# A change to a kernel

A Trainium2 kernel in Tile. Each change is traced through the code before it is run; then its result is given, and at the end why.

## The inputs

The reference program's inputs, by name, type and shape:

~~~text
x: float32 [3125, 256]
src: int32 [103125]
dst: int32 [103125]
L0_gnn_W_rel: float32 [256, 512]
L0_gnn_b_rel: float32 [512]
L0_gnn_W_root: float32 [256, 512]
L0_gnn_W_ih: float32 [2048, 512]
L0_gnn_W_hh: float32 [2048, 512]
L0_gnn_b_ih: float32 [2048]
L0_gnn_b_hh: float32 [2048]
L0_gnn_W_fc: float32 [512, 256]
L0_gnn_b_fc: float32 [256]
L0_mix_kln_weight: float32 [8, 1, 32]
L0_mix_kln_bias: float32 [8, 1, 32]
L0_mix_vln_weight: float32 [8, 1, 32]
L0_mix_vln_bias: float32 [8, 1, 32]
L0_ffn_Wr: float32 [256, 8]
L0_ffn_br: float32 [8]
L0_ffn_ln_g: float32 [8, 256]
L0_ffn_ln_b: float32 [8, 256]
L0_ffn_W1: float32 [8, 256, 1024]
L0_ffn_b1: float32 [8, 1024]
L0_ffn_W2: float32 [8, 1024, 256]
L0_ffn_b2: float32 [8, 256]
~~~

## The kernel

This version passes the check below.

~~~python
from contextlib import ExitStack
import concourse.bass as bass
import concourse.tile as tile
from concourse import mybir
from concourse.bass import ds
from concourse.masks import make_identity
from concourse._compat import with_exitstack
F32 = mybir.dt.float32
I32 = mybir.dt.int32
BF16 = mybir.dt.bfloat16
F32R = mybir.dt.float32r
AF = mybir.ActivationFunctionType
OP = mybir.AluOpType
AX = mybir.AxisListType
N = 3125
C = 256
P = 126
T = 25
LAST = N - (T - 1) * P
NP = T * P
TQ = 4
KC = C // 128
HEADS = 8
HC = C // HEADS
DH = 512
KH = DH // 128
NE = 8
HID = 1024
KF = HID // 128
LN_EPS = 1e-5
MIX_EPS = 1e-5
D = 6
NG = NP // D
GQ = 5
GP = NG // GQ
G = 8
GE = 256
GH = GE // 128
DT = D * T
BANK = 3
BATCH = 3
AC = 252
FAR = 1 << 20
MAGIC = 12582912.0
NONE = 3e38
@with_exitstack
def gps_layer(
    ctx: ExitStack,
    tc: tile.TileContext,
    n_edges: int,
    x, src, dst,
    W_rel, b_rel, W_root, W_ihT, b_ih, b_hh, W_fc, b_fc,
    kln_w, kln_b, vln_w, vln_b,
    Wr, br, ln_g, ln_b, W1, b1, W2, b2,
    out,
):
    nc = tc.nc
    NCP = src.shape[1]
    ROWS = -(-(NP + 128) // 128) * 128
    const = ctx.enter_context(tc.tile_pool(name="const", bufs=1))
    main = ctx.enter_context(tc.tile_pool(name="main", bufs=1))
    gw = ctx.enter_context(tc.tile_pool(name="gw", bufs=1))
    stat = ctx.enter_context(tc.tile_pool(name="stat", bufs=4))
    psum = ctx.enter_context(tc.tile_pool(name="psum", bufs=1, space=bass.MemoryType.PSUM))
    dram = ctx.enter_context(tc.tile_pool(name="dram", bufs=1, space=bass.MemoryType.DRAM))
    def ps_tr():
        return psum.tile([128, 512], F32, tag="tr", name="ps_tr", bufs=2)
    def ps_mm():
        return psum.tile([128, 512], F32, tag="mm", name="ps_mm", bufs=3)
    def ps_o():
        return psum.tile([128, 512], F32, tag="o", name="ps_o", bufs=3)
    def rows_of(vec, n, parts):
        return bass.AP(tensor=vec.tensor, offset=vec.offset, ap=[[0, parts], [1, n]])
    xn_dram = dram.tile([NP, C], F32, name="xn_dram")
    agg_dram = dram.tile([ROWS, C], F32, name="agg_dram")
    src_dram = dram.tile([NCP + GH, 128], F32, name="src_dram")
    dst_dram = dram.tile([NCP + GH, 128], F32, name="dst_dram")
    xT = main.tile([128, KC, NP], F32, name="xT")
    aggT = main.tile([128, KC, NP], F32, name="aggT")
    def tiles_of(ap, t0, t1):
        return ap[t0 * P:t1 * P, :].rearrange("(t p) c -> p t c", p=P)
    def load_nodes(to):
        nc.vector.memset(to[:, T - 1, :], 0.0)
        for t in range(0, T - 1, 6):
            nc.sync.dma_start(to[:, t:t + 6, :], tiles_of(x, t, t + 6))
        nc.sync.dma_start(to[:LAST, T - 1, :], x[(T - 1) * P:N, :])
    edges = ctx.enter_context(ExitStack())
    ep = edges.enter_context(tc.tile_pool(name="edges", bufs=1))
    rowT = ep.tile([128, NG, GH], BF16, name="rowT")
    keyT = ep.tile([128, NG, GH], BF16, name="keyT")
    hi = ep.tile([P, T, C], F32R, name="hi")
    lo = ep.tile([P, T, C], F32R, name="lo")
    normed = ExitStack()
    xn = normed.enter_context(tc.tile_pool(name="norm", bufs=1)).tile([P, T, C], F32, name="xn")
    found = ExitStack()
    sp = found.enter_context(tc.tile_pool(name="find", bufs=1))
    flat = ExitStack()
    qp = flat.enter_context(tc.tile_pool(name="flat", bufs=1))
    raw = qp.tile([128, 2, NCP], I32, name="raw")
    nc.scalar.dma_start(raw[:, 0, :], dst)
    nc.scalar.dma_start(raw[:, 1, :], src)
    behind = qp.tile([128, NCP], I32, name="behind")
    nc.vector.memset(behind[96:, :], FAR)
    nc.scalar.dma_start(behind[:127, :], dst[1:, :])
    nc.scalar.dma_start(behind[127:, :NCP - 1], dst[0:1, 1:])
    firsts = sp.tile([GP, NCP], I32, name="firsts")
    nc.scalar.dma_start(firsts, dst[0:1, :].to_broadcast([GP, NCP]))
    load_nodes(xn)
    ident = const.tile([128, 128], F32, name="ident")
    make_identity(nc, ident)
    cols = const.tile([128, 128], F32, name="cols")
    nc.gpsimd.iota(cols, pattern=[[1, 128]], base=0, channel_multiplier=0,
                   allow_small_or_imprecise_dtypes=True)
    part = const.tile([128, 1], F32, name="part")
    nc.gpsimd.iota(part, pattern=[[0, 1]], base=0, channel_multiplier=1,
                   allow_small_or_imprecise_dtypes=True)
    ones = const.tile([128, 128], F32, name="ones")
    nc.vector.memset(ones, 1.0)
    eps = const.tile([128, 1], F32, name="eps")
    nc.vector.memset(eps, LN_EPS)
    def layernorm(dst_ap, src_ap):
        st = stat.tile([P, 6], F32, name="bn")
        nc.vector.bn_stats(st, src_ap)
        mv = stat.tile([P, 2], F32, name="mv")
        nc.vector.bn_aggr(mv, st)
        sd = stat.tile([P, 1], F32, name="sd")
        nc.scalar.activation(sd, mv[:, 1:2], AF.Sqrt, bias=eps[:P])
        rs = stat.tile([P, 1], F32, name="rs")
        nc.vector.reciprocal(rs, sd)
        nc.vector.tensor_scalar(dst_ap, src_ap, mv[:, 0:1], rs, op0=OP.subtract, op1=OP.mult)
    def transposed(dst_ap, srcs):
        pt = ps_tr()
        for i, s in enumerate(srcs):
            nc.tensor.transpose(pt[:, i * P:(i + 1) * P], s, ident[:P, :P])
        nc.vector.tensor_copy(dst_ap, pt[:, :len(srcs) * P])
    kvbd = const.tile([128, KC, 128], F32, name="kvbd")
    total_i = const.tile([128, 1], I32, name="total_i")
    def find():
        for i, to in ((0, dst_dram), (1, src_dram)):
            ends = qp.tile([128, NCP], F32, name="ends", bufs=2)
            nc.vector.tensor_copy(ends, raw[:, i, :])
            rows = qp.tile([128, NCP // 128 + 1, 128], F32, name="rows", bufs=2)
            nr = -(-NCP // 128)
            for r in range(0, nr, 4):
                pt = ps_tr()
                m = min(4, nr - r)
                for j in range(m):
                    w = min(128, NCP - 128 * (r + j))
                    nc.tensor.transpose(pt[:w, 128 * j:128 * j + 128],
                                        ends[:, 128 * (r + j):128 * (r + j) + w], ident)
                w = min(128, NCP - 128 * (r + m - 1))
                if w == 128:
                    nc.scalar.copy(rows[:, r:r + m, :].rearrange("p r e -> p (r e)"),
                                   pt[:, :m * 128])
                else:
                    nc.scalar.copy(rows[:, r:r + m - 1, :].rearrange("p r e -> p (r e)"),
                                   pt[:, :(m - 1) * 128])
                    nc.scalar.copy(rows[:w, r + m - 1, :], pt[:w, (m - 1) * 128:m * 128])
            nf = NCP // 128
            nc.scalar.dma_start(to[:nf * 128, :].rearrange("(r p) e -> p r e", p=128),
                                rows[:, :nf, :])
            if NCP % 128:
                nc.scalar.dma_start(to[nf * 128:NCP, :], rows[:NCP % 128, nf, :])
            tail = qp.tile([GH, 128], F32, name=f"tail{i}")
            nc.vector.memset(tail, float(FAR) if i == 0 else 0.0)
            nc.scalar.dma_start(to[NCP:, :], tail)
        wrong = const.tile([128, 2], F32, name="wrong")
        order = qp.tile([128, NCP], F32, name="order")
        nc.vector.tensor_tensor(order, raw[:, 0, :], behind, OP.is_gt)
        nc.vector.tensor_reduce(wrong[:, 0:1], order, AX.X, OP.add)
        flat.close()
        gp = found.enter_context(tc.tile_pool(name="groups", bufs=1))
        limit = sp.tile([GP, GQ], F32, name="limit")
        nc.gpsimd.iota(limit, pattern=[[D * GP, GQ]], base=0, channel_multiplier=D,
                       allow_small_or_imprecise_dtypes=True)
        below = sp.tile([GP, GQ], F32, name="below")
        scr = sp.tile([GP, NCP], F32, name="scr")
        for q in range(GQ):
            nc.vector.tensor_scalar(scr, firsts, limit[:, q:q + 1], None, op0=OP.is_lt, op1=OP.add,
                                    accum_out=below[:, q:q + 1])
        at = sp.tile([GP, GQ], F32, name="at")
        nc.vector.tensor_scalar(at, below, -1.0, 0.0, op0=OP.add, op1=OP.max)
        at_i = sp.tile([GP, GQ], I32, name="at_i")
        nc.vector.tensor_copy(at_i, at)
        near = gp.tile([GP, GQ, 128], F32, name="near")
        for q in range(GQ):
            nc.gpsimd.indirect_dma_start(
                out=near[:, q, :], out_offset=None, in_=dst_dram[:, :],
                in_offset=bass.IndirectOffsetOnAxis(ap=at_i[:, q:q + 1], axis=0))
        yield
        for q in range(GQ):
            nc.vector.tensor_scalar(scr[:, :128], near[:, q, :], limit[:, q:q + 1], None,
                                    op0=OP.is_lt, op1=OP.add, accum_out=below[:, q:q + 1])
        begin_i = sp.tile([GP, GQ], I32, name="begin_i")
        nc.vector.scalar_tensor_tensor(begin_i, at, 128.0, below, op0=OP.mult, op1=OP.add)
        g_src = gp.tile([GP, GQ, GE], F32, name="g_src")
        key = gp.tile([GP, GQ, GE], F32, name="key")
        for q in range(GQ):
            for to, of in ((key, dst_dram), (g_src, src_dram)):
                nc.gpsimd.indirect_dma_start(
                    out=to[:, q, :], out_offset=None, in_=of.rearrange("n (e o) -> (n e) o", o=1),
                    in_offset=bass.IndirectOffsetOnAxis(ap=begin_i[:, q:q + 1], axis=0))
        yield
        st_ = gp.tile([GP, GQ, GE], F32, name="st_")
        full = gp.tile([128, GQ], F32, name="full")
        nc.vector.memset(full, 0.0)
        for q in range(GQ):
            nc.vector.tensor_scalar(key[:, q, :], key[:, q, :], limit[:, q:q + 1], None,
                                    op0=OP.subtract)
        nc.vector.tensor_scalar(full[:GP], key[:, :, GE - 1], D - 0.5, None, op0=OP.is_lt)
        nc.vector.tensor_scalar(st_, g_src, -(P - 1) / 2.0, 1.0 / P, op0=OP.add, op1=OP.mult)
        nc.vector.tensor_scalar(st_, st_, MAGIC, MAGIC, op0=OP.add, op1=OP.subtract)
        nc.vector.scalar_tensor_tensor(g_src, st_, -float(P), g_src, op0=OP.mult, op1=OP.add)
        nc.vector.scalar_tensor_tensor(key, key, float(T), st_, op0=OP.mult, op1=OP.add)
        nc.vector.tensor_reduce(wrong[:, 1:2], full, AX.X, OP.add)
        pw = ps_tr()
        nc.tensor.matmul(pw[:, :2], ones, wrong, start=True, stop=True)
        total_f = const.tile([128, 1], F32, name="total_f")
        nc.vector.tensor_reduce(total_f, pw[:, :2], AX.X, OP.add)
        nc.vector.tensor_copy(total_i, total_f)
        off = const.tile([128, 1], F32, name="off")
        nc.vector.tensor_scalar(off, total_f, 1.0, float(FAR), op0=OP.min, op1=OP.mult)
        nc.vector.tensor_scalar(key, key, off[:GP], None, op0=OP.add)
        for of, to in ((g_src, rowT), (key, keyT)):
            for q in range(GQ):
                pt = ps_tr()
                for h in range(GH):
                    nc.tensor.transpose(pt[:, h * GP:(h + 1) * GP], of[:, q, h * 128:h * 128 + 128],
                                        ident[:GP, :GP])
                nc.vector.tensor_copy(to[:, q * GP:(q + 1) * GP, :],
                                      pt[:, :GH * GP].rearrange("p (h g) -> p g h", h=GH))
        found.close()
    steps = find()
    next(steps)
    nc.gpsimd.memset(aggT, 0.0)
    for t in range(T):
        layernorm(xn[:, t, :], xn[:, t, :])
        nc.scalar.copy(hi[:, t, :], xn[:, t, :])
        nc.vector.tensor_tensor(lo[:, t, :], xn[:, t, :], hi[:, t, :], OP.subtract)
        if t == 10:
            next(steps)
        if t % 5 == 4:
            nc.sync.dma_start(tiles_of(xn_dram, t - 4, t + 1), xn[:, t - 4:t + 1, :])
        if t % TQ == TQ - 1 or t == T - 1:
            t0 = t - t % TQ
            for k in range(KC):
                transposed(xT[:, k, t0 * P:(t + 1) * P],
                           [xn[:, u, 128 * k:128 * k + 128] for u in range(t0, t + 1)])
    for _ in steps:
        pass
    with normed:
        with tc.tile_pool(name="mix", bufs=2) as mp:
            TB = 5
            pkv = [ps_o() for _ in range(KC)]
            for b in range(T // TB):
                s = slice(TB * b, TB * b + TB)
                q = xn[:, s, :].rearrange("p t (h c) -> p (t h) c", c=HC)
                nh = TB * HEADS
                mean = stat.tile([P, nh], F32, name="hmean", bufs=2)
                nc.vector.tensor_reduce(mean, q, AX.X, OP.add)
                nc.vector.tensor_scalar(mean, mean, 1.0 / HC, None, op0=OP.mult)
                d = mp.tile([P, nh, HC], F32, name="d")
                nc.vector.tensor_tensor(d, q, mean[:, :, None].to_broadcast([P, nh, HC]),
                                        OP.subtract)
                sq = mp.tile([P, nh, HC], F32, name="sq", bufs=1)
                nc.scalar.activation(sq, d, AF.Square)
                std = stat.tile([P, nh], F32, name="hstd", bufs=2)
                nc.vector.tensor_reduce(std, sq, AX.X, OP.add)
                nc.scalar.activation(std, std, AF.Sqrt, scale=1.0 / (HC - 1))
                nc.vector.tensor_scalar(std, std, MIX_EPS, None, op0=OP.add)
                nc.vector.reciprocal(std, std)
                dn = mp.tile([P, TB, KC, 132], F32, name="dn")
                nc.gpsimd.memset(dn[:, :, :, 128:], 1.0)
                for h in range(KC):
                    nc.vector.tensor_tensor(
                        dn[:, :, h, :128].rearrange("p t (h c) -> p t h c", c=HC),
                        d.rearrange("p (t k h) c -> p t k h c", t=TB, k=KC)[:, :, h],
                        std.rearrange("p (t k h) -> p t k h", t=TB, k=KC)[:, :, h, :, None]
                        .to_broadcast([P, TB, HEADS // KC, HC]), OP.mult)
                for i in range(TB):
                    t = TB * b + i
                    n = P if t < T - 1 else LAST
                    for h in range(KC):
                        nc.tensor.matmul(pkv[h][:, :132], dn[:n, i, h, :128], dn[:n, i, h, :],
                                         start=(t == 0), stop=(t == T - 1))
            wcol = mp.tile([128, 2, KC], F32, name="wcol", bufs=1)
            for i, ap in enumerate((kln_w, kln_b)):
                nc.sync.dma_start(wcol[:, i, :], ap.rearrange("(k p) -> p k", p=128))
            wrow = mp.tile([128, 2, KC, 128], F32, name="wrow", bufs=1)
            for i, ap in enumerate((vln_w, vln_b)):
                nc.sync.dma_start(wrow[:, i].rearrange("p k c -> p (k c)"), rows_of(ap, C, 128))
            heads = mp.tile([128, 128], F32, name="heads", bufs=1)
            nc.vector.memset(heads, 0.0)
            for i in range(128 // HC):
                nc.vector.memset(heads[i * HC:(i + 1) * HC, i * HC:(i + 1) * HC], 1.0 / N)
            for h in range(KC):
                S = mp.tile([128, 132], F32, name="S")
                nc.vector.tensor_copy(S, pkv[h][:, :132])
                kw, kb = wcol[:, 0, h:h + 1], wcol[:, 1, h:h + 1]
                vw, vb = wrow[:, 0, h, :], wrow[:, 1, h, :]
                pt = ps_tr()
                nc.tensor.transpose(pt[:, :128], S[:, 128:129].to_broadcast([128, 128]), ident)
                kn = mp.tile([128, 128], F32, name="kn")
                nc.vector.tensor_scalar(kn, S[:, :128], kw, None, op0=OP.mult)
                nc.vector.scalar_tensor_tensor(kn, pt[:, :128], kb, kn, op0=OP.mult, op1=OP.add)
                k1 = mp.tile([128, 1], F32, name="k1")
                nc.vector.tensor_scalar(k1, kb, float(N), None, op0=OP.mult)
                nc.vector.scalar_tensor_tensor(k1, S[:, 128:129], kw, k1, op0=OP.mult, op1=OP.add)
                nc.vector.tensor_tensor(kn, kn, vw, OP.mult)
                nc.vector.scalar_tensor_tensor(kn, vb, k1, kn, op0=OP.mult, op1=OP.add)
                nc.vector.tensor_tensor(kn, kn, heads, OP.mult)
                nc.vector.tensor_tensor(kvbd[:, h, :], kn, ident, OP.add)
    total = nc.values_load(total_i[0:1, 0:1], min_val=0, max_val=128 * NCP + NG)
    with tc.If(total > 0):
        with tc.tile_pool(name="any", bufs=1) as ap_:
            zero = ap_.tile([128, C], F32, name="zero")
            nc.vector.memset(zero, 0.0)
            for i in range(ROWS // 128):
                nc.sync.dma_start(agg_dram[128 * i:128 * i + 128, :], zero)
            before = ap_.tile([128, 128], F32, name="before")
            nc.vector.tensor_scalar(before, cols, part, None, op0=OP.is_lt)
            spare = ap_.tile([128, 1], F32, name="spare")
            nc.vector.tensor_scalar(spare, part, float(NP), None, op0=OP.add)
            with tc.For_i(0, NCP, 1) as g:
                ge = ap_.tile([128, 2], I32, name="ge")
                nc.sync.dma_start(ge[:, 0:1], src[:, ds(g, 1)])
                nc.sync.dma_start(ge[:, 1:2], dst[:, ds(g, 1)])
                gd = ap_.tile([128, 1], F32, name="gd")
                nc.vector.tensor_copy(gd, ge[:, 1:2])
                real = ap_.tile([128, 1], F32, name="real")
                nc.vector.tensor_scalar(real, gd, float(N), None, op0=OP.is_lt)
                xg = ap_.tile([128, C], F32, name="xg")
                nc.gpsimd.indirect_dma_start(
                    out=xg, out_offset=None, in_=xn_dram[:, :],
                    in_offset=bass.IndirectOffsetOnAxis(ap=ge[:, 0:1], axis=0))
                pt = ps_tr()
                nc.tensor.transpose(pt[:, :128], gd.to_broadcast([128, 128]), ident)
                same = ap_.tile([128, 128], F32, name="same")
                nc.vector.tensor_scalar(same, pt[:, :128], gd, None, op0=OP.is_equal)
                po = ps_o()
                nc.tensor.matmul(po[:, :C], same, xg, start=True, stop=True)
                sums = ap_.tile([128, C], F32, name="sums")
                nc.scalar.copy(sums, po[:, :C])
                scr2 = ap_.tile([128, 128], F32, name="scr2")
                rank = ap_.tile([128, 1], F32, name="rank")
                nc.vector.scalar_tensor_tensor(scr2, same, 1.0, before, op0=OP.mult,
                                               op1=OP.mult, accum_out=rank)
                first = ap_.tile([128, 1], F32, name="first")
                nc.vector.scalar_tensor_tensor(first, rank, 0.0, real, op0=OP.is_equal, op1=OP.mult)
                to = ap_.tile([128, 1], F32, name="to")
                nc.vector.tensor_tensor(to, gd, spare, OP.subtract)
                nc.vector.tensor_tensor(to, to, first, OP.mult)
                to_i = ap_.tile([128, 1], I32, name="to_i")
                nc.vector.tensor_tensor(to_i, to, spare, OP.add)
                nc.gpsimd.indirect_dma_start(
                    out=agg_dram[:, :], out_offset=bass.IndirectOffsetOnAxis(ap=to_i, axis=0),
                    in_=sums, in_offset=None, compute_op=OP.add)
            for t0 in range(0, T, TQ):
                ts = range(t0, min(T, t0 + TQ))
                ag = ap_.tile([P, TQ, C], F32, name="ag")
                nc.sync.dma_start(ag[:, :len(ts), :], tiles_of(agg_dram, t0, t0 + len(ts)))
                for k in range(KC):
                    transposed(aggT[:, k, t0 * P:(t0 + len(ts)) * P],
                               [ag[:, i, 128 * k:128 * k + 128] for i in range(len(ts))])
    with tc.tile_pool(name="adj", bufs=2) as jp:
        two_f = jp.tile([128, DT, GH], F32, name="two_f", bufs=1)
        nc.gpsimd.iota(two_f, pattern=[[1, DT], [0, GH]], base=0, channel_multiplier=0,
                       allow_small_or_imprecise_dtypes=True)
        two = jp.tile([128, 1, DT, GH], BF16, name="two", bufs=1)
        nc.vector.tensor_copy(two[:, 0], two_f)
        def build(A, g0, n):
            hr = jp.tile([128, BATCH, P, GH], BF16, name="hr")
            hk = jp.tile([128, BATCH, DT, GH], BF16, name="hk")
            for to, of, w in ((hr, rowT, P), (hk, keyT, DT)):
                nc.vector.tensor_tensor(
                    to[:, :n], two[:, :, :w, :].to_broadcast([128, n, w, GH]),
                    of[:, g0:g0 + n, None, :].to_broadcast([128, n, w, GH]), OP.is_equal)
            for b in range(0, n, BANK):
                m = min(BANK, n - b)
                pa = ps_mm()
                for i in range(m):
                    for h in range(GH):
                        nc.tensor.matmul(pa[:P, i * DT:(i + 1) * DT], hr[:, b + i, :, h],
                                         hk[:, b + i, :, h], start=(h == 0), stop=(h == GH - 1))
                c0 = (g0 + b) * D % AC
                nc.scalar.copy(A[:, :, c0:c0 + m * D],
                               pa[:P, :m * DT].rearrange("p (d t) -> p t d", t=T))
                yield
        def whole(c):
            A = jp.tile([P, T, AC], F32R, name="A")
            g0, g1 = c * AC // D, min(NG, (c + 1) * AC // D)
            def parts():
                for g in range(g0, g1, BATCH):
                    yield from build(A, g, min(BATCH, g1 - g))
            return A, parts()
        nchunk = -(-NP // AC)
        A, parts = whole(0)
        for _ in parts:
            pass
        for c in range(nchunk):
            n = min(AC, NP - c * AC)
            nxt, parts = whole(c + 1) if c + 1 < nchunk else (None, iter(()))
            pg = [ps_o() for _ in range(KC)]
            for t in range(T):
                for k in range(KC):
                    for of in (hi, lo):
                        nc.tensor.matmul(pg[k][:, :n], of[:, t, 128 * k:128 * k + 128],
                                         A[:, t, :n], start=(t == 0 and of is hi),
                                         stop=(t == T - 1 and of is lo))
                if t % 2:
                    next(parts, None)
            for _ in parts:
                pass
            for k in range(KC):
                col = aggT[:, k, c * AC:c * AC + n]
                nc.vector.tensor_tensor(col, pg[k][:, :n], col, OP.add)
            A = nxt
    edges.close()
    late = ctx.enter_context(tc.tile_pool(name="late", bufs=1))
    base = late.tile([P, T, C], F32, name="base")
    load_nodes(base)
    bfc = late.tile([P, 1, C], F32, name="bfc")
    nc.sync.dma_start(bfc[:, 0, :], rows_of(b_fc, C, P))
    wrel = gw.tile([128, KC, DH], F32, name="wrel")
    wroot = gw.tile([128, KC, DH], F32, name="wroot")
    wih = gw.tile([128, KH, 3, DH], F32, name="wih")
    wfc = gw.tile([128, KH, C], F32, name="wfc")
    brel = gw.tile([128, KH], F32, name="brel")
    bg = gw.tile([128, 4, KH], F32, name="bg")
    bg2 = gw.tile([128, 4, KH], F32, name="bg2")
    nc.sync.dma_start(wrel, W_rel.rearrange("(k p) m -> p k m", p=128))
    nc.sync.dma_start(wroot, W_root.rearrange("(k p) m -> p k m", p=128))
    wv = W_ihT.rearrange("(k p) m -> p k m", p=128)
    for i, gate in enumerate((0, 2, 3)):
        nc.sync.dma_start(wih[:, :, i, :], wv[:, :, gate * DH:(gate + 1) * DH])
    nc.sync.dma_start(wfc, W_fc.rearrange("(k p) m -> p k m", p=128))
    nc.sync.dma_start(brel, b_rel)
    nc.sync.dma_start(bg.rearrange("p g k -> p (g k)"), b_ih)
    nc.sync.dma_start(bg2.rearrange("p g k -> p (g k)"), b_hh)
    nc.vector.tensor_tensor(bg, bg, bg2, OP.add)
    wr = gw.tile([128, KC, NE], F32, name="wr")
    nc.sync.dma_start(wr, Wr.rearrange("(k p) e -> p k e", p=128))
    brb = gw.tile([P, 1, NE], F32, name="brb")
    nc.sync.dma_start(brb[:, 0, :], rows_of(br, NE, P))
    lng = gw.tile([128, NE, KC], F32, name="lng")
    lnb = gw.tile([128, NE, KC], F32, name="lnb")
    b1s = gw.tile([128, NE, KF], F32, name="b1s")
    b2s = gw.tile([NE, C], F32, name="b2s")
    nc.sync.dma_start(lng.rearrange("p e k -> p (e k)"), ln_g)
    nc.sync.dma_start(lnb.rearrange("p e k -> p (e k)"), ln_b)
    nc.sync.dma_start(b1s.rearrange("p e k -> p (e k)"), b1)
    nc.sync.dma_start(b2s, b2)
    ew = ctx.enter_context(tc.tile_pool(name="ew", bufs=2))
    def expert_weights(e):
        w1 = ew.tile([128, KC, HID], F32, name="w1")
        w2 = ew.tile([128, KF, C], F32, name="w2")
        nc.sync.dma_start(w1, W1[e].rearrange("(k p) m -> p k m", p=128))
        nc.sync.dma_start(w2, W2[e].rearrange("(k p) m -> p k m", p=128))
        return w1, w2
    experts = {0: expert_weights(0)}
    gates = const.tile([P, T, NE], F32, name="gates")
    with tc.tile_pool(name="gnn", bufs=1) as hp, tc.tile_pool(name="rt", bufs=2) as rp:
        CT = TQ * P
        def chunk(t0):
            ts = range(t0, min(T, t0 + TQ))
            nt = len(ts)
            n = nt * P
            tok = slice(t0 * P, t0 * P + n)
            nc.gpsimd.tensor_tensor(base[:, t0:t0 + nt, :], base[:, t0:t0 + nt, :],
                                    bfc.to_broadcast([P, nt, C]), OP.add)
            hT = hp.tile([128, KH, CT], F32, name="hT")
            for m in range(KH):
                ms = slice(128 * m, 128 * m + 128)
                pm = ps_mm()
                for k in range(KC):
                    nc.tensor.matmul(pm[:, :n], wroot[:, k, ms], xT[:, k, tok],
                                     start=(k == 0), stop=False)
                for k in range(KC):
                    nc.tensor.matmul(pm[:, :n], wrel[:, k, ms], aggT[:, k, tok],
                                     start=False, stop=(k == KC - 1))
                nc.scalar.activation(hT[:, m, :n], pm[:, :n], AF.Relu, bias=brel[:, m:m + 1])
            hl = hp.tile([128, KH, CT], F32, name="hl")
            for m in range(KH):
                act = hp.tile([128, 3, CT], F32, name="act", bufs=2)
                for i, gate in enumerate((0, 2, 3)):
                    pm = ps_mm()
                    for k in range(KH):
                        nc.tensor.matmul(pm[:, :n], wih[:, k, i, 128 * m:128 * m + 128],
                                         hT[:, k, :n], start=(k == 0), stop=(k == KH - 1))
                    nc.scalar.activation(act[:, i, :n], pm[:, :n],
                                         AF.Tanh if gate == 2 else AF.Sigmoid,
                                         bias=bg[:, gate, m:m + 1])
                nc.vector.tensor_tensor(act[:, 0, :n], act[:, 0, :n], act[:, 1, :n], OP.mult)
                nc.scalar.activation(act[:, 1, :n], act[:, 0, :n], AF.Tanh)
                nc.vector.tensor_tensor(hl[:, m, :n], act[:, 2, :n], act[:, 1, :n], OP.mult)
            xl = rp.tile([P, TQ, C], F32, name="xl")
            x2 = rp.tile([P, TQ, C], F32, name="x2")
            for i, t in enumerate(ts):
                po = ps_o()[:P, :C]
                for k in range(KH):
                    nc.tensor.matmul(po, hl[:, k, i * P:(i + 1) * P], wfc[:, k, :],
                                     start=(k == 0), stop=False)
                for k in range(KC):
                    nc.tensor.matmul(po[:, 128 * k:128 * k + 128], xT[:, k, t * P:(t + 1) * P],
                                     kvbd[:, k, :], start=False, stop=(k == KC - 1))
                nc.vector.tensor_tensor(base[:, t, :], po, base[:, t, :], OP.add)
                layernorm(xl[:, i, :], base[:, t, :])
                layernorm(x2[:, i, :], xl[:, i, :])
            lT = rp.tile([128, KC, CT], F32, name="lT", bufs=1)
            for k in range(KC):
                ks = slice(128 * k, 128 * k + 128)
                transposed(lT[:, k, :n], [xl[:, i, ks] for i in range(nt)])
                transposed(xT[:, k, tok], [x2[:, i, ks] for i in range(nt)])
            pr = ps_tr()
            for i in range(nt):
                for k in range(KC):
                    nc.tensor.matmul(pr[:P, i * NE:(i + 1) * NE], lT[:, k, i * P:(i + 1) * P],
                                     wr[:, k, :], start=(k == 0), stop=(k == KC - 1))
            shape = [P, nt, NE]
            def wide(name):
                return rp.tile([P, TQ, NE], F32, name=name)[:, :nt, :]
            def row(name):
                return rp.tile([P, TQ], F32, name=name)[:, :nt]
            def over(r):
                return r[:, :, None].to_broadcast(shape)
            lg = wide("lg")
            nc.vector.tensor_tensor(lg, pr[:P, :nt * NE].rearrange("p (t e) -> p t e", e=NE),
                                    brb.to_broadcast(shape), OP.add)
            top = row("top")
            nc.vector.tensor_reduce(top, lg, AX.X, OP.max)
            pb = wide("pb")
            nc.vector.tensor_tensor(pb, lg, over(top), OP.subtract)
            nc.scalar.activation(pb, pb, AF.Exp)
            den = row("den")
            nc.vector.tensor_reduce(den, pb, AX.X, OP.add)
            nc.vector.reciprocal(den, den)
            nc.vector.tensor_tensor(pb, pb, over(den), OP.mult)
            chosen = wide("chosen")
            left = lg
            for r in range(2):
                if r:
                    left = wide("left")
                    nc.vector.scalar_tensor_tensor(left, chosen, -NONE, lg, op0=OP.mult, op1=OP.add)
                    top = row("top2")
                    nc.vector.tensor_reduce(top, left, AX.X, OP.max)
                pos = wide(f"pos{r}")
                nc.vector.tensor_tensor(pos, left, over(top), OP.is_lt)
                nc.vector.scalar_tensor_tensor(
                    pos, pos, float(NE),
                    cols[:P, None, :NE].to_broadcast(shape), op0=OP.mult, op1=OP.add)
                low = row(f"low{r}")
                nc.vector.tensor_reduce(low, pos, AX.X, OP.min)
                hit = chosen if r == 0 else wide("hit")
                nc.vector.tensor_tensor(hit, cols[:P, None, :NE].to_broadcast(shape), over(low),
                                        OP.is_equal)
                if r:
                    nc.vector.tensor_tensor(chosen, chosen, hit, OP.add)
            nc.vector.tensor_tensor(pb, pb, chosen, OP.mult)
            two = row("two")
            nc.vector.tensor_reduce(two, pb, AX.X, OP.add)
            nc.vector.reciprocal(two, two)
            gt = gates[:, t0:t0 + nt, :]
            nc.vector.tensor_tensor(gt, pb, over(two), OP.mult)
            pg = ps_tr()
            for i, t in enumerate(ts):
                nc.tensor.transpose(pg[:NE, i * P:(i + 1) * P], gates[:, t, :], ident[:P, :P])
            gT = rp.tile([NE, CT], F32, name="gT")
            nc.vector.tensor_copy(gT[:, :n], pg[:NE, :n])
            for i, t in enumerate(ts):
                po = ps_o()[:P, :C]
                nc.tensor.matmul(po, gT[:, i * P:(i + 1) * P], b2s, start=True, stop=True)
                nc.vector.tensor_tensor(base[:, t, :], po, base[:, t, :], OP.add)
        for t0 in range(0, T, TQ):
            chunk(t0)
    with tc.tile_pool(name="ffn", bufs=2) as fp:
        for e in range(NE):
            w1, w2 = experts[e]
            if e + 1 < NE:
                experts[e + 1] = expert_weights(e + 1)
            for t0 in range(0, T, TQ):
                ts = range(t0, min(T, t0 + TQ))
                n = len(ts) * P
                xe = fp.tile([128, KC, TQ * P], F32, name="xe")
                for k in range(KC):
                    nc.vector.tensor_scalar(xe[:, k, :n], xT[:, k, t0 * P:t0 * P + n],
                                            lng[:, e, k:k + 1], lnb[:, e, k:k + 1],
                                            op0=OP.mult, op1=OP.add)
                hf = fp.tile([128, KF, TQ * P], F32, name="hf")
                for m in range(KF):
                    pm = ps_mm()
                    for k in range(KC):
                        nc.tensor.matmul(pm[:, :n], w1[:, k, 128 * m:128 * m + 128], xe[:, k, :n],
                                         start=(k == 0), stop=(k == KC - 1))
                    nc.scalar.activation(hf[:, m, :n], pm[:, :n], AF.Gelu, bias=b1s[:, e, m:m + 1])
                for i, t in enumerate(ts):
                    po = ps_o()[:P, :C]
                    for m in range(KF):
                        nc.tensor.matmul(po, hf[:, m, i * P:(i + 1) * P], w2[:, m, :],
                                         start=(m == 0), stop=(m == KF - 1))
                    nc.vector.scalar_tensor_tensor(base[:, t, :], po, gates[:, t, e:e + 1],
                                                   base[:, t, :], op0=OP.mult, op1=OP.add)
                if e == NE - 1:
                    for t in ts:
                        r = P if t < T - 1 else LAST
                        nc.sync.dma_start(out[t * P:t * P + r, :], base[:r, t, :])
def kernel(**inputs):
    import numpy as _np
    import concourse.bacc as _bacc
    import concourse.tile as _tile
    from concourse import mybir as _mybir
    from concourse.bass_utils import run_bass_kernel_spmd as _run
    a = {k: _np.asarray(v) for k, v in inputs.items()}
    n_edges = a["src"].shape[0]
    n_pad = -n_edges % (128 * G)
    def edges(v, fill):
        return _np.concatenate([v, _np.full(n_pad, fill, v.dtype)]).reshape(-1, 128).T
    def columns(v):
        return v.reshape(-1, 128).T
    ordered = {
        "x": a["x"],
        "src": edges(a["src"], 0),
        "dst": edges(a["dst"], FAR),
        "W_rel": a["L0_gnn_W_rel"],
        "b_rel": columns(a["L0_gnn_b_rel"]),
        "W_root": a["L0_gnn_W_root"],
        "W_ihT": a["L0_gnn_W_ih"].T,
        "b_ih": columns(a["L0_gnn_b_ih"]),
        "b_hh": columns(a["L0_gnn_b_hh"]),
        "W_fc": a["L0_gnn_W_fc"],
        "b_fc": a["L0_gnn_b_fc"],
        "kln_w": a["L0_mix_kln_weight"].reshape(-1),
        "kln_b": a["L0_mix_kln_bias"].reshape(-1),
        "vln_w": a["L0_mix_vln_weight"].reshape(-1),
        "vln_b": a["L0_mix_vln_bias"].reshape(-1),
        "Wr": a["L0_ffn_Wr"],
        "br": a["L0_ffn_br"],
        "ln_g": columns(a["L0_ffn_ln_g"]),
        "ln_b": columns(a["L0_ffn_ln_b"]),
        "W1": a["L0_ffn_W1"],
        "b1": columns(a["L0_ffn_b1"]),
        "W2": a["L0_ffn_W2"],
        "b2": a["L0_ffn_b2"],
    }
    nc = _bacc.Bacc("TRN2", target_bir_lowering=False, num_devices=1)
    arrays, args = {}, []
    for name, v in ordered.items():
        v = _np.ascontiguousarray(v)
        arrays[f"in_{name}_dram"] = v
        args.append(nc.dram_tensor(f"in_{name}_dram", v.shape, _mybir.dt.from_np(v.dtype),
                                   kind="ExternalInput").ap())
    args.append(nc.dram_tensor("out_0_dram", a["x"].shape, F32, kind="ExternalOutput").ap())
    with _tile.TileContext(nc) as tc:
        gps_layer(tc, n_edges, *args)
    r = _run(nc, [arrays], core_ids=[0])
    return r.results[0]["out_0_dram"]
~~~

## The check

Each version is built for the chip and then run in the instruction-level simulator with its race detector on. The run must end, and the outputs must be finite and agree with the reference within bounds. A version can fail by a data race, a semaphore race, a deadlock, NaN or inf, wrong values, a read of memory that it has not written, or a refusal by the build. The simulator fills memory that was never written with NaN and refuses most reads of bytes that still belong to an earlier tile. Tile gives a tile its slot at its first write; tiles of one tag take their slots in the order in which the code first writes them, while other ready work may be reordered; a deadlock over slots is found when the kernel is built. The race detector takes semaphore waits and drains, with what follows from them, as order. Queue order serves between TensorE's matmuls and transposes, except in the row-tile case below; on another engine it does not order a compute instruction's write after an earlier compute instruction's read, whatever the distance. It also counts as data races, when nothing orders them, two engines on one PSUM bank and 32-partition quadrant, reads included; two matmuls from different row tiles of one tiling mode into one bank and quadrant; and two Pool instructions in which different Q7 cores both read or both write the same 16 partitions, the cores being counted from each operand's start partition. A wait on an engine's compute instruction covers its earlier compute instructions. Most reads of SBUF or PSUM bytes last written under another tensor's name are refused, padding included.

## Change 1, to the kernel above

~~~diff
--- before.py
+++ after.py
@@ -33,6 +33,13 @@
 NG = NP // D
 GQ = 5
 GP = NG // GQ
+SB = 256
+NX = N // SB + 1
+NBLK = 2 * N // SB + NE
+R = -(-N // SB) * SB
+ROW = C + NE + 1
+XROWS = NE * R + SB
+KS = 2 * KC + KF
 G = 8
 GE = 256
 GH = GE // 128
@@ -73,6 +80,8 @@
         return bass.AP(tensor=vec.tensor, offset=vec.offset, ap=[[0, parts], [1, n]])
     xn_dram = dram.tile([NP, C], F32, name="xn_dram")
     agg_dram = dram.tile([ROWS, C], F32, name="agg_dram")
+    xs_dram = dram.tile([XROWS, ROW], F32, name="xs_dram")
+    acc_dram = dram.tile([N + 128, C], F32, name="acc_dram")
     src_dram = dram.tile([NCP + GH, 128], F32, name="src_dram")
     dst_dram = dram.tile([NCP + GH, 128], F32, name="dst_dram")
     xT = main.tile([128, KC, NP], F32, name="xT")
@@ -248,6 +257,14 @@
                            [xn[:, u, 128 * k:128 * k + 128] for u in range(t0, t + 1)])
     for _ in steps:
         pass
+    blank = ep.tile([128, ROW], F32, name="blank")
+    nc.gpsimd.memset(blank, 0.0)
+    nc.gpsimd.iota(blank[:, C + NE:].bitcast(I32), pattern=[[0, 1]], base=N, channel_multiplier=1)
+    xs_b = xs_dram.rearrange("(n p) c -> p n c", p=128)
+    nb = XROWS // 128
+    for i in range(0, nb, 42):
+        w = min(42, nb - i)
+        nc.sync.dma_start(xs_b[:, i:i + w, :], blank[:, None, :].to_broadcast([128, w, ROW]))
     with normed:
         with tc.tile_pool(name="mix", bufs=2) as mp:
             TB = 5
@@ -442,23 +459,30 @@
     nc.sync.dma_start(wr, Wr.rearrange("(k p) e -> p k e", p=128))
     brb = gw.tile([P, 1, NE], F32, name="brb")
     nc.sync.dma_start(brb[:, 0, :], rows_of(br, NE, P))
-    lng = gw.tile([128, NE, KC], F32, name="lng")
-    lnb = gw.tile([128, NE, KC], F32, name="lnb")
-    b1s = gw.tile([128, NE, KF], F32, name="b1s")
     b2s = gw.tile([NE, C], F32, name="b2s")
-    nc.sync.dma_start(lng.rearrange("p e k -> p (e k)"), ln_g)
-    nc.sync.dma_start(lnb.rearrange("p e k -> p (e k)"), ln_b)
-    nc.sync.dma_start(b1s.rearrange("p e k -> p (e k)"), b1)
     nc.sync.dma_start(b2s, b2)
-    ew = ctx.enter_context(tc.tile_pool(name="ew", bufs=2))
-    def expert_weights(e):
-        w1 = ew.tile([128, KC, HID], F32, name="w1")
-        w2 = ew.tile([128, KF, C], F32, name="w2")
-        nc.sync.dma_start(w1, W1[e].rearrange("(k p) m -> p k m", p=128))
-        nc.sync.dma_start(w2, W2[e].rearrange("(k p) m -> p k m", p=128))
-        return w1, w2
-    experts = {0: expert_weights(0)}
+    keep = ctx.enter_context(tc.tile_pool(name="keep", bufs=1))
+    tri = keep.tile([P, P], BF16, name="tri")
+    nc.vector.tensor_scalar(tri, cols[:P, :P], part[:P], None, op0=OP.is_gt)
+    onesb = keep.tile([P, 128], BF16, name="onesb")
+    nc.vector.memset(onesb, 1.0)
+    first = keep.tile([128, 1, NE], F32, name="first")
+    nc.vector.tensor_scalar(first[:, 0, :], cols[:, :NE], float(R), None, op0=OP.mult)
+    token = keep.tile([P, T], I32, name="token")
+    nc.gpsimd.iota(token, pattern=[[P, T]], base=0, channel_multiplier=1)
+    valid = keep.tile([P, 1], F32, name="valid")
+    nc.vector.tensor_scalar(valid, part[:P], float(LAST), None, op0=OP.is_lt)
+    seen = keep.tile([P, NE], BF16, name="seen")
+    nc.vector.memset(seen, 0.0)
     gates = const.tile([P, T, NE], F32, name="gates")
+    small = keep.tile([128, KS, NE], F32, name="small")
+    with tc.tile_pool(name="cols", bufs=1) as cp:
+        o = 0
+        for ap, k in ((ln_g, KC), (ln_b, KC), (b1, KF)):
+            of = cp.tile([128, NE, k], F32, name=f"of{o}")
+            nc.sync.dma_start(of.rearrange("p e k -> p (e k)"), ap)
+            nc.vector.tensor_copy(small[:, o:o + k, :], of.rearrange("p e k -> p k e"))
+            o += k
     with tc.tile_pool(name="gnn", bufs=1) as hp, tc.tile_pool(name="rt", bufs=2) as rp:
         CT = TQ * P
         def chunk(t0):
@@ -494,7 +518,7 @@
                 nc.scalar.activation(act[:, 1, :n], act[:, 0, :n], AF.Tanh)
                 nc.vector.tensor_tensor(hl[:, m, :n], act[:, 2, :n], act[:, 1, :n], OP.mult)
             xl = rp.tile([P, TQ, C], F32, name="xl")
-            x2 = rp.tile([P, TQ, C], F32, name="x2")
+            rows = rp.tile([P, TQ, ROW], F32, name="rows")
             for i, t in enumerate(ts):
                 po = ps_o()[:P, :C]
                 for k in range(KH):
@@ -505,12 +529,11 @@
                                      kvbd[:, k, :], start=False, stop=(k == KC - 1))
                 nc.vector.tensor_tensor(base[:, t, :], po, base[:, t, :], OP.add)
                 layernorm(xl[:, i, :], base[:, t, :])
-                layernorm(x2[:, i, :], xl[:, i, :])
+                layernorm(rows[:, i, :C], xl[:, i, :])
             lT = rp.tile([128, KC, CT], F32, name="lT", bufs=1)
             for k in range(KC):
                 ks = slice(128 * k, 128 * k + 128)
                 transposed(lT[:, k, :n], [xl[:, i, ks] for i in range(nt)])
-                transposed(xT[:, k, tok], [x2[:, i, ks] for i in range(nt)])
             pr = ps_tr()
             for i in range(nt):
                 for k in range(KC):
@@ -535,12 +558,12 @@
             nc.vector.tensor_reduce(den, pb, AX.X, OP.add)
             nc.vector.reciprocal(den, den)
             nc.vector.tensor_tensor(pb, pb, over(den), OP.mult)
-            chosen = wide("chosen")
+            hits = [wide("hit0"), wide("hit1")]
             left = lg
             for r in range(2):
                 if r:
                     left = wide("left")
-                    nc.vector.scalar_tensor_tensor(left, chosen, -NONE, lg, op0=OP.mult, op1=OP.add)
+                    nc.vector.scalar_tensor_tensor(left, hits[0], -NONE, lg, op0=OP.mult, op1=OP.add)
                     top = row("top2")
                     nc.vector.tensor_reduce(top, left, AX.X, OP.max)
                 pos = wide(f"pos{r}")
@@ -550,17 +573,47 @@
                     cols[:P, None, :NE].to_broadcast(shape), op0=OP.mult, op1=OP.add)
                 low = row(f"low{r}")
                 nc.vector.tensor_reduce(low, pos, AX.X, OP.min)
-                hit = chosen if r == 0 else wide("hit")
-                nc.vector.tensor_tensor(hit, cols[:P, None, :NE].to_broadcast(shape), over(low),
+                nc.vector.tensor_tensor(hits[r], cols[:P, None, :NE].to_broadcast(shape), over(low),
                                         OP.is_equal)
-                if r:
-                    nc.vector.tensor_tensor(chosen, chosen, hit, OP.add)
+            chosen = rp.tile([P, TQ, NE], BF16, name="chosen")[:, :nt, :]
+            nc.vector.tensor_tensor(chosen, hits[0], hits[1], OP.add)
             nc.vector.tensor_tensor(pb, pb, chosen, OP.mult)
             two = row("two")
             nc.vector.tensor_reduce(two, pb, AX.X, OP.add)
             nc.vector.reciprocal(two, two)
             gt = gates[:, t0:t0 + nt, :]
             nc.vector.tensor_tensor(gt, pb, over(two), OP.mult)
+            if ts[-1] == T - 1:
+                nc.vector.tensor_scalar(chosen[:, nt - 1, :], chosen[:, nt - 1, :], valid, None,
+                                        op0=OP.mult)
+            prior = rp.tile([P, TQ, NE], BF16, name="prior")
+            for i in range(nt):
+                nc.vector.tensor_copy(prior[:, i, :], seen)
+                nc.vector.tensor_tensor(seen, seen, chosen[:, i, :], OP.add)
+            pp = ps_tr()[:P, :nt * NE]
+            nc.tensor.matmul(pp, tri, chosen.rearrange("p t e -> p (t e)"), start=True, stop=False)
+            nc.tensor.matmul(pp, onesb[:, :P], prior[:, :nt, :].rearrange("p t e -> p (t e)"),
+                             start=False, stop=True)
+            slot = wide("slot")
+            nc.vector.tensor_tensor(slot, pp.rearrange("p (t e) -> p t e", e=NE),
+                                    first[:P].to_broadcast(shape), OP.add)
+            nc.vector.tensor_copy(rows[:, :nt, C:C + NE], gt)
+            nc.vector.tensor_copy(rows[:, :nt, C + NE:].bitcast(I32), token[:, t0:t0 + nt, None])
+            for r in range(2):
+                mine = wide(f"mine{r}")
+                nc.vector.tensor_tensor(mine, slot, hits[r], OP.mult)
+                at = rp.tile([P, TQ], F32, name=f"at{r}")
+                nc.vector.tensor_reduce(at[:, :nt], mine, AX.X, OP.add)
+                at_i = rp.tile([P, TQ], I32, name=f"at_i{r}")
+                nc.vector.tensor_copy(at_i[:, :nt], at[:, :nt])
+                for i, t in enumerate(ts):
+                    w = P if t < T - 1 else LAST
+                    put = nc.gpsimd.indirect_dma_start(
+                        out=xs_dram[:, :],
+                        out_offset=bass.IndirectOffsetOnAxis(ap=at_i[:w, i:i + 1], axis=0),
+                        in_=rows[:w, i, :], in_offset=None)
+                    tc.declare_no_dep(put.ins, group="puts", reason="rows of their own")
+                    tc.add_to_no_dep_group("puts", put.ins)
             pg = ps_tr()
             for i, t in enumerate(ts):
                 nc.tensor.transpose(pg[:NE, i * P:(i + 1) * P], gates[:, t, :], ident[:P, :P])
@@ -570,39 +623,113 @@
                 po = ps_o()[:P, :C]
                 nc.tensor.matmul(po, gT[:, i * P:(i + 1) * P], b2s, start=True, stop=True)
                 nc.vector.tensor_tensor(base[:, t, :], po, base[:, t, :], OP.add)
+            nc.sync.dma_start(acc_dram[t0 * P:(t0 + nt) * P, :].rearrange("(t p) c -> p t c", p=P),
+                              base[:, t0:t0 + nt, :])
         for t0 in range(0, T, TQ):
             chunk(t0)
-    with tc.tile_pool(name="ffn", bufs=2) as fp:
+    ND = NBLK - NE
+    with tc.tile_pool(name="plan", bufs=1) as lp:
+        steps = lp.tile([128, 1, NX - 1], F32, name="steps")
+        nc.vector.tensor_scalar(steps[:, 0, :], cols[:, :NX - 1], 1.0, float(SB),
+                                op0=OP.add, op1=OP.mult)
+        upto = lp.tile([128, NE, NE], F32, name="upto")
         for e in range(NE):
-            w1, w2 = experts[e]
-            if e + 1 < NE:
-                experts[e + 1] = expert_weights(e + 1)
-            for t0 in range(0, T, TQ):
-                ts = range(t0, min(T, t0 + TQ))
-                n = len(ts) * P
-                xe = fp.tile([128, KC, TQ * P], F32, name="xe")
+            nc.vector.tensor_scalar(upto[:, e, :], cols[:, :NE], float(e), None, op0=OP.is_le)
+        pc = ps_tr()[:, :NE]
+        nc.tensor.matmul(pc, onesb, seen, start=True, stop=True)
+        held = lp.tile([128, NE], F32, name="held")
+        nc.vector.tensor_copy(held, pc)
+        full = lp.tile([128, NE, NX - 1], F32, name="full")
+        nc.vector.tensor_tensor(full, held[:, :, None].to_broadcast([128, NE, NX - 1]),
+                                steps.to_broadcast([128, NE, NX - 1]), OP.is_gt)
+        more = lp.tile([128, 1, NE], F32, name="more")
+        nc.vector.tensor_reduce(more[:, 0, :], full, AX.X, OP.add)
+        nc.vector.tensor_tensor(upto, upto, more.to_broadcast([128, NE, NE]), OP.mult)
+        ends = lp.tile([128, 1, NE], F32, name="ends")
+        nc.vector.tensor_reduce(ends[:, 0, :], upto, AX.X, OP.add)
+        past = lp.tile([128, ND, NE], F32, name="past")
+        nc.vector.tensor_tensor(past, cols[:, :ND, None].to_broadcast([128, ND, NE]),
+                                ends.to_broadcast([128, ND, NE]), OP.is_ge)
+        who = lp.tile([128, ND, 1], F32, name="who")
+        nc.vector.tensor_reduce(who[:, :, 0], past, AX.X, OP.add)
+        nc.vector.tensor_tensor(past, past, more.to_broadcast([128, ND, NE]), OP.mult)
+        gone = lp.tile([128, ND], F32, name="gone")
+        nc.vector.tensor_reduce(gone, past, AX.X, OP.add)
+        nc.vector.tensor_tensor(gone, cols[:, :ND], gone, OP.subtract)
+        nc.vector.tensor_scalar(gone, gone, 1.0, float(SB), op0=OP.add, op1=OP.mult)
+        nc.vector.scalar_tensor_tensor(gone, who[:, :, 0], float(R), gone, op0=OP.mult, op1=OP.add)
+        nc.vector.tensor_scalar(gone, gone, float(NE * R), None, op0=OP.min)
+        begin_i = keep.tile([128, ND], I32, name="begin_i")
+        nc.vector.tensor_copy(begin_i, gone)
+        is_who = keep.tile([128, ND, NE], F32, name="is_who")
+        nc.vector.tensor_tensor(is_who, who.to_broadcast([128, ND, NE]),
+                                cols[:, None, :NE].to_broadcast([128, ND, NE]), OP.is_equal)
+        nc.vector.tensor_scalar(gone, who[:, :, 0], float(NE - 1), None, op0=OP.min)
+        who_i = keep.tile([128, ND], I32, name="who_i")
+        nc.vector.tensor_copy(who_i, gone)
+    SP = (mybir.EngineType.SP,)
+    NH = SB // 128
+    with tc.tile_pool(name="ffn", bufs=2) as fp, tc.tile_pool(name="ew", bufs=3) as ew:
+        for b in range(NBLK):
+            if b < NE:
+                begin, e = b * R, b
+                xs_b, w1_b, w2_b = xs_dram[begin:begin + SB, :], W1[e], W2[e]
+            else:
+                j = b - NE
+                begin = nc.values_load(begin_i[0:1, j:j + 1], engines=SP, min_val=0, max_val=NE * R)
+                e = nc.values_load(who_i[0:1, j:j + 1], engines=SP, min_val=0, max_val=NE - 1)
+                xs_b = xs_dram[ds(begin, SB), :]
+                w1_b, w2_b = (w[ds(e, 1), :, :].rearrange("o r m -> (o r) m") for w in (W1, W2))
+            w1 = ew.tile([128, KC, HID], F32, name="w1")
+            w2 = ew.tile([128, KF, C], F32, name="w2")
+            nc.sync.dma_start(w1, w1_b.rearrange("(k p) m -> p k m", p=128))
+            nc.sync.dma_start(w2, w2_b.rearrange("(k p) m -> p k m", p=128))
+            if b < NE:
+                sm = small[:, :, b]
+            else:
+                all_ = fp.tile([128, KS, NE], F32, name="all_")
+                nc.vector.tensor_tensor(all_, small,
+                                        is_who[:, j:j + 1, :].to_broadcast([128, KS, NE]), OP.mult)
+                sm = fp.tile([128, KS], F32, name="sm")
+                nc.vector.tensor_reduce(sm, all_, AX.X, OP.add)
+            lng, lnb, b1s = sm[:, :KC], sm[:, KC:2 * KC], sm[:, 2 * KC:]
+            xs = fp.tile([128, NH, ROW], F32, name="xs", bufs=3)
+            nc.sync.dma_start(xs, xs_b.rearrange("(h p) c -> p h c", p=128))
+            pt = ps_tr()
+            for k in range(KC):
+                for h in range(NH):
+                    nc.tensor.transpose(pt[:, k * SB + h * 128:k * SB + h * 128 + 128],
+                                        xs[:, h, 128 * k:128 * k + 128], ident)
+            xe = fp.tile([128, KC, SB], F32, name="xe")
+            for k in range(KC):
+                nc.vector.tensor_scalar(xe[:, k, :], pt[:, k * SB:(k + 1) * SB],
+                                        lng[:, k:k + 1], lnb[:, k:k + 1], op0=OP.mult, op1=OP.add)
+            hf = fp.tile([128, KF, SB], F32, name="hf")
+            for m in range(KF):
+                pm = ps_mm()[:, :SB]
                 for k in range(KC):
-                    nc.vector.tensor_scalar(xe[:, k, :n], xT[:, k, t0 * P:t0 * P + n],
-                                            lng[:, e, k:k + 1], lnb[:, e, k:k + 1],
-                                            op0=OP.mult, op1=OP.add)
-                hf = fp.tile([128, KF, TQ * P], F32, name="hf")
+                    nc.tensor.matmul(pm, w1[:, k, 128 * m:128 * m + 128], xe[:, k, :],
+                                     start=(k == 0), stop=(k == KC - 1))
+                nc.scalar.activation(hf[:, m, :], pm, AF.Gelu, bias=b1s[:, m:m + 1])
+            for h in range(NH):
+                if b < NE:
+                    gate = xs[:, h, C + e:C + e + 1]
+                else:
+                    gate = fp.tile([128, 1], F32, name="gate", bufs=4)
+                    scr = fp.tile([128, NE], F32, name="scr", bufs=4)
+                    nc.vector.scalar_tensor_tensor(scr, xs[:, h, C:C + NE], 1.0, is_who[:, j, :],
+                                                   op0=OP.mult, op1=OP.mult, accum_out=gate)
+                po = ps_o()[:, :C]
                 for m in range(KF):
-                    pm = ps_mm()
-                    for k in range(KC):
-                        nc.tensor.matmul(pm[:, :n], w1[:, k, 128 * m:128 * m + 128], xe[:, k, :n],
-                                         start=(k == 0), stop=(k == KC - 1))
-                    nc.scalar.activation(hf[:, m, :n], pm[:, :n], AF.Gelu, bias=b1s[:, e, m:m + 1])
-                for i, t in enumerate(ts):
-                    po = ps_o()[:P, :C]
-                    for m in range(KF):
-                        nc.tensor.matmul(po, hf[:, m, i * P:(i + 1) * P], w2[:, m, :],
-                                         start=(m == 0), stop=(m == KF - 1))
-                    nc.vector.scalar_tensor_tensor(base[:, t, :], po, gates[:, t, e:e + 1],
-                                                   base[:, t, :], op0=OP.mult, op1=OP.add)
-                if e == NE - 1:
-                    for t in ts:
-                        r = P if t < T - 1 else LAST
-                        nc.sync.dma_start(out[t * P:t * P + r, :], base[:r, t, :])
+                    nc.tensor.matmul(po, hf[:, m, 128 * h:128 * h + 128], w2[:, m, :],
+                                     start=(m == 0), stop=(m == KF - 1))
+                y = fp.tile([128, C], F32, name="y", bufs=4)
+                nc.vector.tensor_scalar(y, po, gate, None, op0=OP.mult)
+                nc.gpsimd.indirect_dma_start(
+                    out=acc_dram[:, :],
+                    out_offset=bass.IndirectOffsetOnAxis(ap=xs[:, h, C + NE:].bitcast(I32), axis=0),
+                    in_=y, in_offset=None, compute_op=OP.add)
+    nc.sync.dma_start(out, acc_dram[:N, :])
 def kernel(**inputs):
     import numpy as _np
     import concourse.bacc as _bacc
~~~

### Trace

**Step 1. The hunks, in order.**
- Constants: SB=256, NX=13, NBLK=24+8=32, R=3328, ROW=265, XROWS=26880, KS=12.
- New DRAM tiles: `xs_dram` [26880, 265] and `acc_dram` [3253, 256].
- `blank` in pool `edges`, zeros plus an integer column, is copied over `xs_dram`.
- Pool `ew` and the resident expert constants go. Pool `keep` arrives with `tri`, `onesb`, `first`, `token`, `valid`, `seen`, `small`.
- In `chunk`: `x2` becomes `rows`, the second write of `xT` goes, and `hits` replaces `chosen`/`hit`. Slot arithmetic, scatters into `xs_dram` and a store of `base` into `acc_dram` are added.
- Pool `plan` computes `begin_i`, `who_i`, `is_who`.
- The expert loop runs over 32 blocks of 256 rows, with SP register offsets and an accumulating scatter into `acc_dram`. The last copy is `out` from `acc_dram[:N, :]`.

**Step 2. The blank fill.** `nb` = 26880/128 = 210; the loop runs i = 0, 42, 84, 126, 168, each with w=42, so all 210 blocks are covered. The source is a step-0 read, which a DMA may repeat. `memset` writes `blank` and then `iota` overwrites column 264; both start at partition 0, so each Q7 core touches its own partitions. Row 128n+p of `xs_dram` thus holds zeros, zero gates and the integer 3125+p. Every row is written before any scatter.

**Step 3. Are the slots right?** `tri[k,m]` is 1 where m>k, so the first matmul counts earlier partitions of the same tile. `prior[:, i]` takes `seen` before tile i is added, and the ones matmul sums it over partitions. For t=0 the prior is 0; at t=12 it holds up to 12 per partition; at t=24 up to 24. These are exact in bf16. Products accumulate in fp32 PSUM, in one bank, at most 32 columns. At t=24 `valid` clears partitions from 101 up (LAST = 3125 − 3024 = 101), and the scatter uses `w` = 101. Slots e·3328 + position stay below 26624 and are distinct, since one token has two different experts. The dropped dependency among `puts` therefore concerns disjoint rows; how that declaration is tracked for later readers is not printed.

**Step 4. Is `rows` complete?** `layernorm(rows[:, i, :C], ...)` fills 0..255, `tensor_copy` of `gt` fills 256..263, and the bitcast copy of `token` fills 264. All 126 partitions are written for every i below nt, and the last chunk has nt=1. No unwritten column is sent.

**Step 5. The plan.** `steps` is 256..3072. `more[e]` counts those below `held[e]`, that is ceil(c/256)−1. `upto` times `more`, reduced, gives cumulative `ends`. For j, `who` counts the ends ≤ j, and `gone` becomes who·R + (local index+1)·256. The sum of `more` is at most floor(6242/256)=24=ND, so no block is lost. A spare j has who=8: 26624 plus at least 256, clipped to 26624, and rows 26624..26879 are blank. There `is_who` is all zero, so scale, bias and gate are 0, and `who_i` is clipped to 7. Both register ranges fit their tensors.

**Step 6. Operands of the expert block.** The transposes put 2·256 columns in one 2 KiB bank. `xe` reads PSUM once with two [128,1] fp32 scalars. `pm` is 256 columns and `po` 256. `y` multiplies PSUM by an SBUF scalar, all legal for the Vector engine. `gate` for b<8 is `xs` column 256+b, and otherwise an accumulator output over eight products. Pools `plan`, `gnn` and `rt` have closed. The `ew` weights take 3·16384 bytes per partition where 2·16384 stood, and the resident constants that left partly pay for it. `ps_tr`, `ps_mm` and `ps_o` slots each free after their reader, with no circular wait among printed lines.

**Step 7. Which rows of `acc_dram` are written, and which does the accumulate touch?** The only plain writer is `nc.sync.dma_start(acc_dram[t0 * P:(t0 + nt) * P, :]...`. First trip: t0=0, rows 0..503. Middle: t0=12, rows 1512..2015. Last: t0=24, nt=1, rows 3024..3149. So rows 0..3149 are written, and 3150..3252 are not.

The accumulating scatter takes its index from `xs[:, h, C + NE:]`. For a blank row at partition p that index is 3125+p, from 3125 to 3252. Partitions 0..24 meet rows 3125..3149, written with padded `base`. Partitions 25..127 meet rows 3150..3252.

Is a blank row certain to be processed? The 32 blocks cover 8192 rows and only 6250 are real, so up to 1942 are blank. A fully blank 128-row half must also occur: 64 halves hold 6250 rows, and at most one half per expert is partly filled, so many are wholly blank. The event does not hang on the routing.

Does adding zero avoid the read? The Trainium skill's DMA page says that an accumulate reads its destination and writes it later. `y` is 0 there, yet the old bytes of rows 3150..3252 are fetched. They are never written, so they hold NaN, and NaN plus 0 is stored back. `out` copies only `acc_dram[:N, :]`, so no NaN reaches the result, but the read itself happens.

**Step 8. Did the passing code cover this case?** In the conditional path `for i in range(ROWS // 128)` clears every row of `agg_dram`, spare rows included, before `compute_op=OP.add`. No matching fill exists for `acc_dram`; `blank` goes only to `xs_b`.

**Step 9. Remaining places.** Successive accumulates overlap in rows, and nothing exempts them from the tracked dependencies; only the `puts` are exempt. Within one DMA the 128 indices are distinct: real tokens are unique per expert and each blank partition has its own row. The old second write of `xT` had readers only in the old loop, so its removal leaves none behind.

**Step 10. Weighing.** Routing, slots, plan and operand shapes close. The one fault standing is the read-modify-write of `acc_dram` rows 3150..3252, certain on every schedule. The values at N rows would be right, so the forecast rests on the check counting an accumulate's fetch of unwritten DRAM as a read. If reported through the fill value it would look like NaN on the way. The forecast is a refused read of memory never written.

Verdict before the run: it reads memory that it has not written, or goes out of bounds (chance of passing: 36 in 100).

### Result

The version passed the check. It also gave the right result on a Trainium2 chip.

## Why change 1 passed

A near version produced NaN or inf:

~~~text
NonfiniteError: two_6875 has 200 nonfinite elements, 19.841269841269842%
~~~

From that version to this one:

~~~diff
--- before.py
+++ after.py
@@ -578,7 +578,4 @@
             chosen = rp.tile([P, TQ, NE], BF16, name="chosen")[:, :nt, :]
             nc.vector.tensor_tensor(chosen, hits[0], hits[1], OP.add)
-            if ts[-1] == T - 1:
-                nc.vector.tensor_scalar(chosen[:, nt - 1, :], chosen[:, nt - 1, :], valid, None,
-                                        op0=OP.mult)
             nc.vector.tensor_tensor(pb, pb, chosen, OP.mult)
             two = row("two")
@@ -587,4 +584,7 @@
             gt = gates[:, t0:t0 + nt, :]
             nc.vector.tensor_tensor(gt, pb, over(two), OP.mult)
+            if ts[-1] == T - 1:
+                nc.vector.tensor_scalar(chosen[:, nt - 1, :], chosen[:, nt - 1, :], valid, None,
+                                        op0=OP.mult)
             prior = rp.tile([P, TQ, NE], BF16, name="prior")
             for i in range(nt):
~~~

Every line that must stay finite does. In the last chunk, padded partitions 101 to 125 (LAST = 101) must not be counted into slots, yet still need a nonzero divisor. Here `two` is reduced from `pb * chosen`, inverted and used for `gt`; only then does `valid` zero `chosen[:, nt - 1, :]`. So `tri`, `prior` and `seen` count only real tokens, and the padded `two` is a sum of two softmax terms.

The near version masked first: 25 partitions got `two` = 0, an infinite reciprocal, and the multiply by `over(two)` read it. That view has 126·1·8 = 1008 elements, and 25·8 = 200 are nonfinite, 19.84%: exactly the message. The rule is arithmetic in the code, pinned by the message.

The other exposed place is the accumulate into `acc_dram` rows 3150 to 3252, which no plain store writes first. `nc.sync.dma_start(out, acc_dram[:N, :])` copies rows 0 to 3124 only, and real tokens carry indices below 3125, so those rows cannot touch the result. The run raised no refusal for them; the reason is not shown.

The trace in hindsight. Step 10 went wrong, and the verdict with it. Step 7's rows are right, and the DMA page does say an accumulate reads its destination, but step 10 took this fetch for a fault that the check refuses, and the run raised none. The passing version still has those unwritten rows; they lie past the rows that `acc_dram[:N, :]` copies, as step 7 itself noted about the output. The printed check speaks of memory not written, so the forecast was arguable, but the run did not bear it out.

Step 3 named `valid` and missed its position. It never asked whether `nc.vector.reciprocal(two, two)` comes before the mask, though the order is printed and decides the finite result.

Smaller slips: step 7's "up to 1942" blank rows is exactly 8192 − 6250 = 1942 row visits. Step 5's 6242 assumes all eight experts are used; with only two it is 6248, and the bound is still 24. Step 6 says that the resident constants that left partly pay for the third weight buffer, but `small` holds the same 96 values per partition as `lng`, `lnb` and `b1s` did, so they free nothing.

To carry over. When a change masks padded tokens out of a routing choice, check that the mask comes after any sum of that choice is inverted, since a fully masked row gives a zero divisor. For a scatter of filler rows, also check that no later copy reaches the rows they land on.
